# A change to a kernel

A Trainium2 kernel in Tile. Each change is traced through the code before it is run; then its result is given, and at the end why.

## The inputs

From the reference program:

~~~python
kernel_name = 'mk_gnn_ffn_d4_gnn_r16_cf23c2'
~~~

The reference program's inputs, by name, type and shape:

~~~text
x: float32 [625, 512]
src: int32 [10000]
dst: int32 [10000]
edge_weight: float32 [10000]
L0_gnn_W: float32 [512, 512]
L0_gnn_b: float32 [512]
L0_ffn_ln1_g: float32 [512]
L0_ffn_ln1_b: float32 [512]
L0_ffn_Wq: float32 [512, 512]
L0_ffn_bq: float32 [512]
L0_ffn_Wk: float32 [512, 512]
L0_ffn_bk: float32 [512]
L0_ffn_Wv: float32 [512, 512]
L0_ffn_bv: float32 [512]
L0_ffn_Wo: float32 [512, 512]
L0_ffn_bo: float32 [512]
L0_ffn_gate_W: float32 [512, 8]
L0_ffn_gate_b: float32 [8]
L0_ffn_W1: float32 [8, 512, 2048]
L0_ffn_b1: float32 [8, 2048]
L0_ffn_W2: float32 [8, 2048, 512]
L0_ffn_b2: float32 [8, 512]
L1_gnn_W: float32 [512, 512]
L1_gnn_b: float32 [512]
L1_ffn_ln_g: float32 [512]
L1_ffn_ln_b: float32 [512]
L1_ffn_wg_group: float32 [512, 4]
L1_ffn_wg_inner: float32 [4, 512, 8]
L1_ffn_W1: float32 [4, 8, 512, 128]
L1_ffn_b1: float32 [4, 8, 128]
L1_ffn_W2: float32 [4, 8, 128, 512]
L1_ffn_b2: float32 [4, 8, 512]
L1_ffn_gln_g: float32 [4, 512]
L1_ffn_gln_b: float32 [4, 512]
L2_gnn_gate_W: float32 [512, 4]
L2_gnn_gate_b: float32 [4]
L2_gnn_Wl: float32 [4, 2, 512, 512]
L2_gnn_bl: float32 [4, 2, 512]
L2_gnn_Wr: float32 [4, 2, 512, 512]
L2_ffn_W_ih: float32 [4, 2048, 512]
L2_ffn_W_hh: float32 [4, 2048, 512]
L2_ffn_b_ih: float32 [4, 2048]
L2_ffn_b_hh: float32 [4, 2048]
L2_ffn_W_sel: float32 [4, 1536]
L2_ffn_b_sel: float32 [4]
L3_gnn_W1: float32 [512, 1024]
L3_gnn_b1: float32 [1024]
L3_gnn_W2: float32 [1024, 512]
L3_gnn_b2: float32 [512]
L3_ffn_pos_w: float32 [512, 1, 3]
L3_ffn_pos_b: float32 [512]
L3_ffn_qkv_w: float32 [1536, 512]
L3_ffn_qkv_b: float32 [1536]
L3_ffn_wo_w: float32 [512, 512]
L3_ffn_wo_b: float32 [512]
~~~

## The kernel

This version passes the check below. Parts that the changes do not touch are left out, as marked.

~~~python
from contextlib import ExitStack
import concourse.bass as bass
import concourse.tile as tile
from concourse import mybir
from concourse.bass import ds
from concourse._compat import with_exitstack
F32 = mybir.dt.float32
F16 = mybir.dt.float16
BF16 = mybir.dt.bfloat16
I32 = mybir.dt.int32
U32 = mybir.dt.uint32
AF = mybir.ActivationFunctionType
# ... lines 13 to 15 left out
PSUM = bass.MemoryType.PSUM
DRAM = bass.MemoryType.DRAM
N, D, P, NT = 625, 512, 125, 5
KC = D // 128
HALVES = ((0, 313), (313, 312))
EDGES = 10000
EC = EDGES // P
EPS = 1e-5
NEG = -3.0e38
FAR = -1.0e30
HEADS = 8
# ... lines 27 to 31 left out
class Ctx:
    def __init__(self, tc, ins, out, stack):
# ... lines 34 to 37 left out
        self.dram = pool("scratch", 1, space=DRAM)
        self.stack, self.mid = stack, None
        self.open_mid("right")
        part = self.keep.tile([128, 1], F32, name="part")
        nc.gpsimd.iota(part, pattern=[[0, 1]], base=0, channel_multiplier=1,
                       allow_small_or_imprecise_dtypes=True)
        self.ident = self.keep.tile([128, 128], F32, name="ident")
        nc.vector.tensor_scalar(self.ident, self.iota[:, :128], part, None, op0=ALU.is_equal)
# ... lines 46 to 51 left out
    def open_mid(self, side):
# ... lines 53 to 56 left out
        self.small = pool("small", 2)
# ... lines 58 to 61 left out
    def weight(self, src, a):
        t = self.weights.tile([128, 2048], F32, name="w")
        v = t.rearrange("p (a b) -> p a b", a=a)
        self.nc.sync.dma_start(v, src)
        return v
    def row_bcast(self, pool, src, n, name, bufs=None):
        t = pool.tile([128, n], F32, name=name, **({"bufs": bufs} if bufs else {}))
        self.nc.scalar.dma_start(t, bass.AP(tensor=src.tensor, offset=src.offset, ap=[[0, 128], [1, n]]))
        return t
    def columns(self, pool, ps, src, n, name):
        rows = self.small.tile([128, 128], F32, name="rows")
        self.nc.scalar.dma_start(rows[:n], src)
        return self.flip(pool, ps, rows, n, name)
    def flip(self, pool, ps, rows, n, name):
        pt = ps.tile([128, 512], F32, name="pt")
        self.nc.tensor.transpose(pt[:, :n], rows[:n], self.ident[:n, :n])
        t = pool.tile([128, n], F32, name=name)
        self.nc.vector.tensor_copy(t, pt[:, :n])
        return t
    def rsqrt(self, out, v, shape):
        nc = self.nc
        s = self.small.tile(shape, F32, name="rs_s", tag=f"rs_s{shape[-1]}")
        nc.scalar.activation(s, v, AF.Sqrt)
        nc.vector.reciprocal(out, s)
        nc.vector.tensor_mul(s, out, out)
# ... lines 87 to 109 stand in the diff
            pt = ps.tile([128, 512], F32, name="pt")
            for k in range(KC):
                nc.tensor.transpose(pt[:, k * P:(k + 1) * P], src[:, t, k * 128:(k + 1) * 128],
                                    self.ident[:P, :P])
            self.copy(t, dst[:, :, t * P:(t + 1) * P], pt[:, :KC * P].rearrange("p (k n) -> p k n", k=KC))
    def copy(self, turn, dst, src):
        if turn % 2:
            self.nc.scalar.copy(dst, src)
        else:
            self.nc.vector.tensor_copy(dst, src)
    def top8(self, values, n, pool):
        nc = self.nc
        mx = pool.tile([P, n, 8], F32, name="top_v")
        at = pool.tile([P, n, 8], U32, name="top_i")
        for i in range(n):
            nc.vector.max(mx[:, i], values[:, i])
            nc.vector.max_index(at[:, i], mx[:, i], values[:, i])
        atf = pool.tile([P, n, 8], F32, name="top_f")
        nc.vector.tensor_copy(atf, at)
        return mx, atf
    def one_hot(self, out, atf, i, weight, n):
        nc = self.nc
        cols = self.iota[:P, None, :8].to_broadcast([P, n, 8])
        nc.vector.tensor_tensor(out, cols, atf[:, :, i:i + 1].to_broadcast([P, n, 8]), ALU.is_equal)
        nc.vector.tensor_tensor(out, out, weight.to_broadcast([P, n, 8]), ALU.mult)
# ... lines 135 to 142 left out
    def aggregate_T(self, ps, dst, m, h):
        for f in range(KC):
            for i, (n0, w) in enumerate(HALVES):
                pa = ps.tile([128, 512], F32, name="pa")
                for s in range(NT):
                    self.nc.tensor.matmul(pa[:, :w], h[:, s, f * 128:(f + 1) * 128], m[:, s, n0:n0 + w],
                                          start=s == 0, stop=s == NT - 1)
                self.copy(i, dst[:, f, n0:n0 + w], pa[:, :w])
    def linear(self, out, xT, t, w, start=True, stop=True):
        k_n = w.shape[1]
        for k in range(k_n):
            self.nc.tensor.matmul(out, xT[:, k, t * P:(t + 1) * P], w[:, k, :],
                                  start=start and k == 0, stop=stop and k == k_n - 1)
    def linear_T(self, out, xT, n0, w, wt, c, start=True, stop=True):
        k_n = wt.shape[1]
# ... lines 158 to 213 stand in the diff
    with ExitStack() as st:
        E = st.enter_context
        pool = E(tc.tile_pool(name="g", bufs=1))
        hot = E(tc.tile_pool(name="g_hot", bufs=4))
        pse = E(tc.tile_pool(name="g_ps", bufs=1, space=PSUM))
        ps = E(tc.tile_pool(name="g_ps2", bufs=1, space=PSUM))
        src = pool.tile([P, 2, EC], I32, name="edge_i")
        nc.sync.dma_start(src[:, 0], I["src"].rearrange("(p c) -> p c", p=P))
        nc.sync.dma_start(src[:, 1], I["dst"].rearrange("(p c) -> p c", p=P))
        ew = pool.tile([P, EC], F32, name="edge_w")
        nc.sync.dma_start(ew, I["edge_weight"].rearrange("(p c) -> p c", p=P))
        ef = pool.tile([P, 2, EC], F32, name="edge_f")
        nc.vector.tensor_copy(ef, src)
        iota = pool.tile([P, N], F16, name="iota16")
        nc.vector.tensor_copy(iota, C.iota[:P])
        part = pool.tile([P, 3, EC], F32, name="part")
        short = pool.tile([P, EC], BF16, name="short")
        for k in range(3):
            nc.vector.tensor_copy(short, ew)
            nc.vector.tensor_copy(part[:, k], short)
            if k < 2:
                nc.vector.tensor_sub(ew, ew, part[:, k])
        count = pool.tile([P, NT, N], F32, name="count")
        weighted = pool.tile([P, NT, N], F32, name="weighted")
        def edge_pass(dst, columns, between):
            wide = [pse.tile([P, W0], F32, name=f"wide{t}") for t in range(NT)]
            rest = [pse.tile([P, 4, 128], F32, name=f"rest{i}") for i in range(2)]
            for c in range(EC):
                hs = hot.tile([P, N], BF16, name="hot_src")
                nc.vector.tensor_scalar(hs, iota, ef[:, 0, c:c + 1], None, op0=ALU.is_equal)
                moving = columns(c)
                for t in range(NT):
                    for k, hd in enumerate(moving):
                        first, last = c == 0 and k == 0, c == EC - 1 and k == len(moving) - 1
                        nc.tensor.matmul(wide[t], hs[:, t * P:(t + 1) * P], hd[:, :W0], start=first, stop=last)
                        nc.tensor.matmul(rest[t // 4][:, t % 4, :W1], hs[:, t * P:(t + 1) * P], hd[:, W0:],
                                         start=first and t % 4 == 0, stop=last, skip_group_check=True)
                if between and c % 5 in (1, 3):
                    between.pop(0)()
            for t in range(NT):
                C.copy(t, dst[:, t, :W0], wide[t])
                C.copy(t + 1, dst[:, t, W0:], rest[t // 4][:, t % 4, :W1])
        def hot_dst(c, k=None):
            hd = hot.tile([P, N], BF16, name="hot_dst", tag=f"hot_dst{k}")
            if k is None:
                nc.vector.tensor_scalar(hd, iota, ef[:, 1, c:c + 1], None, op0=ALU.is_equal)
            else:
                nc.vector.tensor_scalar(hd, iota, ef[:, 1, c:c + 1], part[:, k, c:c + 1],
                                        op0=ALU.is_equal, op1=ALU.mult)
            return hd
        edge_pass(count, lambda c: [hot_dst(c)], [])
        T = lambda shape, name: pool.tile(shape, F32, name=name)
# ... lines 266 to 268 left out
        xn, h = T([P, NT, D], "xn"), T([P, NT, D], "h")
        xT = T([128, KC, N], "xT")
        w = C.weight(I["L0_gnn_WT"].rearrange("(k p) n -> p k n", p=128), KC)
        bias = C.row_bcast(pool, I["L0_gnn_b"], D, "bias")
        todo = []
        do = todo.append
# ... lines 275 to 278 left out
        def targets(n0, w_):
            pr = ps.tile([128, 512], F32, name="pt")
            for s in range(NT):
                nc.tensor.matmul(pr[:P, :w_], C.ones[:P, :P], count[:, s, n0:n0 + w_],
                                 start=s == 0, stop=s == NT - 1)
            nc.vector.tensor_copy(drow[:, n0:n0 + w_], pr[:P, :w_])
# ... lines 285 to 296 left out
        def source_row(t):
            if t == 0:
                nc.vector.tensor_mul(ssq, scol, scol)
            dg = C.small.tile([P, P], F32, name="junk")
            nc.vector.tensor_scalar(dg, C.ident[:P, :P], scol[:, t:t + 1], None, op0=ALU.mult)
            pr = ps.tile([128, 512], F32, name="pt")
# ... lines 303 to 307 left out
        def target_col():
            for t in range(NT):
                junk = C.small.tile([P, P], F32, name="junk")
                nc.vector.scalar_tensor_tensor(junk, C.ident[:P, :P], 1.0, trow[:, t * P:(t + 1) * P],
                                               op0=ALU.mult, op1=ALU.mult, accum_out=tcol[:, t:t + 1])
# ... lines 313 to 317 left out
        def turn(t):
            pt = ps.tile([128, 512], F32, name="pt")
            for k in range(KC):
                nc.tensor.transpose(pt[:, k * P:(k + 1) * P], xn[:, t, k * 128:(k + 1) * 128], C.ident[:P, :P])
            nc.scalar.copy(xT[:, :, t * P:(t + 1) * P], pt[:, :KC * P].rearrange("p (k n) -> p k n", k=KC))
        def hidden(t):
            ph = ps.tile([128, 512], F32, name="pt")
            C.linear(ph[:P], xT, t, w)
            nc.vector.tensor_add(h[:, t], ph[:P], bias[:P])
        def layer(t):
            po = ps.tile([128, 512], F32, name="pt")
            C.aggregate(po[:P], m0, t, h)
            nc.vector.scalar_tensor_tensor(C.x[:, t], po[:P], 0.0, C.x[:, t], op0=ALU.max, op1=ALU.add)
        each = lambda f: [do(lambda f=f, t=t: f(t)) for t in range(NT)]
        do(lambda: C.layernorm(xn, C.x))
# ... lines 333 to 338 left out
        do(lambda: [targets(n0, w_) for n0, w_ in HALVES])
# ... lines 340 to 349 left out
def L0_ffn(C):
    nc, tc, I = C.nc, C.tc, C.ins
    E8, FF = 8, 2048
    W = lambda name: I["L0_ffn_" + name]
    with ExitStack() as st:
        E = st.enter_context
        pool = E(tc.tile_pool(name="a", bufs=1))
        xn = pool.tile([P, NT, D], F32, name="xn")
        ring = E(tc.tile_pool(name="a_w", bufs=RING))
        parts = [(e, q, n) for e in range(E8) for q in range(4) for n in ("W1", "W2")]
        loaded = {}
        def load(upto):
            for key in parts[len(loaded):upto]:
                e, q, n = key
                src = W(n)[e, :, q * 512:(q + 1) * 512] if n == "W1" else W(n)[e, q * 512:(q + 1) * 512, :]
                w = ring.tile([128, KC, 512], F32, name="ring")
                nc.sync.dma_start(w, src.rearrange("(k p) n -> p k n", p=128))
                loaded[key] = w
        load(RING)
        C.layernorm(xn, C.x)
# ... lines 370 to 382 stand in the diff
                    for c in range(KC):
                        for n0, n in HALVES:
                            pq = ps.tile([128, 512], F32, name="pq")
                            C.linear_T(pq[:, :n], xT, n0, n, wt, c)
                            nc.scalar.activation(dst[:, c, n0:n0 + n], pq[:, :n], AF.Identity,
                                                 bias=col[:, c:c + 1])
                wt = C.weight(W("Wv").rearrange("(k p) n -> p k n", p=128), KC)
                bv = C.row_bcast(pool, W("bv"), D, "bias", 2)
                for t in range(NT):
# ... lines 392 to 409 stand in the diff
        most = pool.tile([1, 1], I32, name="most")
        with ExitStack() as st2:
            E2 = st2.enter_context
            rpool = E2(tc.tile_pool(name="a_r", bufs=1))
            R = lambda shape, name: rpool.tile(shape, F32, name=name)
            slots = R([P, E8 * SLOTS], "slots")
            nc.gpsimd.iota(slots, pattern=[[1, E8 * SLOTS]], base=0, channel_multiplier=0,
                           allow_small_or_imprecise_dtypes=True)
            place = R([128, E8], "place")
            nc.gpsimd.iota(place, pattern=[[SLOTS, E8]], base=0, channel_multiplier=1,
                           allow_small_or_imprecise_dtypes=True)
# ... lines 421 to 427 left out
            with tc.tile_pool(name="a_ps3", bufs=2, space=PSUM) as ps:
                C.feature_major(ps, tT, t_tok)
                gw = pool.tile([128, KC, E8], F32, name="gw")
                nc.scalar.dma_start(gw, W("gate_W").rearrange("(k p) e -> p k e", p=128))
                gb = C.row_bcast(pool, W("gate_b"), E8, "gb")
                pg = ps.tile([P, NT, E8], F32, name="pg", bufs=1)
                for t in range(NT):
                    C.linear(pg[:, t], tT, t, gw)
                pr = pool.tile([P, NT, E8], F32, name="probs")
                nc.vector.tensor_tensor(pr, pg, gb[:P, None, :].to_broadcast([P, NT, E8]), ALU.add)
                mx = pool.tile([P, NT], F32, name="gmax")
                nc.vector.reduce_max(mx, pr, axis=AX.X)
                nc.vector.tensor_tensor(pr, pr, mx[:, :, None].to_broadcast([P, NT, E8]), ALU.subtract)
                nc.scalar.activation(pr, pr, AF.Exp)
                nc.vector.reduce_sum(mx, pr, axis=AX.X)
                nc.vector.reciprocal(mx, mx)
                nc.vector.tensor_tensor(pr, pr, mx[:, :, None].to_broadcast([P, NT, E8]), ALU.mult)
# ... lines 445 to 447 left out
                nc.vector.tensor_tensor(oh, cols, tf[:, :, 0:1].to_broadcast([P, NT, E8]), ALU.is_equal)
# ... lines 449 to 457 left out
                nc.vector.tensor_scalar(late, rk, float(SLOTS), None, op0=ALU.is_ge)
                nc.vector.scalar_tensor_tensor(slot, tf[:, :, 0], float(SLOTS), rk, op0=ALU.mult, op1=ALU.add)
                nc.vector.scalar_tensor_tensor(slot, late, float(2 * E8 * SLOTS), slot, op0=ALU.mult, op1=ALU.add)
# ... lines 461 to 464 left out
                nc.vector.tensor_mul(mx, gv, late)
                nc.vector.tensor_tensor(sel, oh, mx[:, :, None].to_broadcast([P, NT, E8]), ALU.mult)
                for t in range(NT):
                    nc.vector.tensor_scalar(G[:, t], slots, slot[:, t:t + 1], None, op0=ALU.is_equal)
                for h in range(E8 * SLOTS // 512):
                    for k in range(KC):
                        pt = ps.tile([128, 512], F32, name="pt")
                        for t in range(NT):
                            nc.tensor.matmul(pt, t_tok[:, t, k * 128:(k + 1) * 128], G[:, t, h * 512:(h + 1) * 512],
                                             start=t == 0, stop=t == NT - 1)
                        C.copy(k, xg[:, k, h * 512:(h + 1) * 512], pt)
                for t in range(NT):
                    dg = C.small.tile([P, P], F32, name="junk")
                    nc.vector.tensor_scalar(dg, C.ident[:P, :P], slot[:, t:t + 1], None, op0=ALU.mult)
                    pt = ps.tile([128, 512], F32, name="pt")
                    nc.tensor.matmul(pt[:, :P], C.ones[:P], dg, start=True, stop=True)
                    nc.vector.tensor_copy(srow[:, t * P:(t + 1) * P], pt[:, :P])
                b1 = C.columns(pool, ps, W("b1").rearrange("e (c p) -> (e c) p", p=128), 128, "b1")
            work = E2(tc.tile_pool(name="a_work", bufs=2))
            ps_h = E2(tc.tile_pool(name="a_ps_h", bufs=2, space=PSUM))
            ps_y = E2(tc.tile_pool(name="a_ps_y", bufs=1, space=PSUM))
            ps_o = E2(tc.tile_pool(name="a_ps_o", bufs=1, space=PSUM))
            acc = [ps_o.tile([P, D], F32, name=f"eo{t}") for t in range(NT)]
            state = {}
# ... lines 489 to 501 left out
            def second(e, q):
                load(parts.index((e, q, "W2")) + 1 + RING)
                hid, w2 = state[e, q], loaded[e, q, "W2"]
                if q == 0:
                    state[e] = ps_y.tile([128, D], F32, name="y")
# ... lines 507 to 534 left out
def L0_late(C, pool, tT, sel):
    nc, tc = C.nc, C.tc
    E8 = 8
    W = lambda name: C.ins["L0_ffn_" + name]
    with ExitStack() as st:
        E = st.enter_context
        pool = E(tc.tile_pool(name="al", bufs=1))
        out = pool.tile([P, NT, D], F32, name="out")
        with tc.tile_pool(name="al_ps", bufs=2, space=PSUM) as ps:
# ... lines 544 to 546 left out
            for t in range(NT):
                pt = ps.tile([128, 512], F32, name="pt")
                nc.tensor.transpose(pt[:E8, :P], sel[:, t], C.ident[:P, :P])
                nc.vector.tensor_copy(selT[:, t], pt[:E8, :P])
                po = ps.tile([P, D], F32, name="po")
# ... lines 552 to 556 left out
        ps_o = E(tc.tile_pool(name="al_ps_o", bufs=1, space=PSUM))
        for e in range(E8):
            acc = [ps_o.tile([P, D], F32, name=f"eo{t}") for t in range(NT)]
            for q in range(4):
                w1 = C.weight(W("W1")[e, :, q * 512:(q + 1) * 512].rearrange("(k p) n -> p k n", p=128), KC)
                w2 = C.weight(W("W2")[e, q * 512:(q + 1) * 512, :].rearrange("(k p) n -> p k n", p=128), KC)
                for c in range(4):
                    f = q * 4 + c
                    hid = hid_pool.tile([128, N], F32, name="hid")
                    for n0, n in HALVES:
                        ph = ps_h.tile([128, 512], F32, name="ph")
                        C.linear_T(ph[:, :n], tT, n0, n, w1, c)
                        nc.scalar.activation(hid[:, n0:n0 + n], ph[:, :n], AF.Gelu_apprx_tanh,
                                             bias=b1[:, e * 16 + f:e * 16 + f + 1])
# ... lines 571 to 578 left out
def L1_gnn(C):
    nc, tc, I = C.nc, C.tc, C.ins
    with ExitStack() as st:
        E = st.enter_context
        pool = E(tc.tile_pool(name="b", bufs=1))
        ps = E(tc.tile_pool(name="b_ps", bufs=2, space=PSUM))
        m = C.load_graph(pool, "weighted")
        xn = pool.tile([P, NT, D], F32, name="xn")
# ... lines 587 to 590 left out
        bias = C.row_bcast(pool, I["L1_gnn_b"], D, "bias")
# ... lines 592 to 596 left out
        for t in range(NT):
            po = ps.tile([P, D], F32, name="ph")
# ... lines 599 to 603 left out
def L1_ffn(C):
    nc, tc, I = C.nc, C.tc, C.ins
    G, EX, NG = 4, 8, 5
    W = lambda name: I["L1_ffn_" + name]
    with ExitStack() as st:
        E = st.enter_context
# ... lines 610 to 617 left out
        with tc.tile_pool(name="c_ps", bufs=2, space=PSUM) as ps:
# ... lines 619 to 661 left out
        with tc.tile_pool(name="c_ps1", bufs=2, space=PSUM) as ps:
            for t in range(NT):
                pt = ps.tile([128, 512], F32, name="pt")
# ... lines 665 to 667 left out
            for t in range(NT):
                po = ps.tile([P, D], F32, name="po")
# ... lines 670 to 672 left out
        rows = E(tc.tile_pool(name="c_rows", bufs=2))
# ... lines 674 to 676 left out
        ps_o = E(tc.tile_pool(name="c_ps_o", bufs=1, space=PSUM))
        state = {}
        def first(g, ex):
# ... lines 680 to 687 left out
            src = gates[32 * g + ex:32 * g + ex + 1, :]
            nc.sync.dma_start(iw, bass.AP(tensor=src.tensor, offset=src.offset, ap=[[0, 128], [1, N]]))
            hid = hid_pool.tile([128, N], F32, name="hid")
            for n0, w in HALVES:
                ph = ps_h.tile([128, 512], F32, name="ph")
                C.linear_T(ph[:, :w], zT, n0, w, w1[:, ex % 4], 0)
                nc.scalar.activation(hid[:, n0:n0 + w], ph[:, :w], AF.Relu,
                                     bias=b1[:, g * EX + ex:g * EX + ex + 1])
                nc.vector.tensor_mul(hid[:, n0:n0 + w], hid[:, n0:n0 + w], iw[:, n0:n0 + w])
            state[g, ex] = hid, w2[:, ex % 4]
        def second(g, ex):
            hid, w2 = state[g, ex]
            if ex == 0:
                state[g] = [ps_o.tile([P, D], F32, name=f"acc{t}") for t in range(NT)]
# ... lines 702 to 708 left out
        def norm(g):
            gg = C.row_bcast(rows, W("gln_g")[g], D, "gln_g")
            moe = rows.tile([P, NT, D], F32, name="moe")
            st_ = C.small.tile([P, NT, 6], F32, name="ln_st")
            mv = C.small.tile([P, NT, 2], F32, name="ln_mv")
# ... lines 714 to 727 left out
        for i, step in enumerate(steps):
# ... lines 729 to 732 left out
def L2_gnn(C):
    nc, tc, I = C.nc, C.tc, C.ins
    EX = 4
    W = lambda name: I["L2_gnn_" + name]
    with ExitStack() as st:
        E = st.enter_context
        pool = E(tc.tile_pool(name="d", bufs=1))
        m = C.load_graph(pool, "mean")
        xn = pool.tile([P, NT, D], F32, name="xn")
# ... lines 742 to 744 left out
        with tc.tile_pool(name="d_ps", bufs=2, space=PSUM) as ps:
# ... lines 746 to 771 left out
        work = E(tc.tile_pool(name="d_work", bufs=2))
        ps_h = E(tc.tile_pool(name="d_ps_h", bufs=3, space=PSUM))
        ps_o = E(tc.tile_pool(name="d_ps_o", bufs=4, space=PSUM))
        for e in range(EX):
            wl, wr = (C.weight(W(n)[e, 0].rearrange("(k p) n -> p k n", p=128), KC) for n in ("Wl", "Wr"))
            hT = work.tile([128, KC, N], F32, name="hT")
            for c in range(KC):
                for n0, w in HALVES:
# ... lines 780 to 782 left out
                    nc.scalar.activation(hT[:, c, n0:n0 + w], ph[:, :w], AF.Relu,
                                         bias=bl[:, e * 8 + c:e * 8 + c + 1])
# ... lines 785 to 787 left out
            for t in range(NT):
                po = ps_o.tile([P, D], F32, name="po")
                C.linear(po, hT, t, wl)
                C.copy(t, hw[:, t], po)
            for t in range(NT):
                po = ps_o.tile([P, D], F32, name="po")
# ... lines 794 to 799 left out
def L2_ffn(C):
    nc, tc, I = C.nc, C.tc, C.ins
    S = 4
    W = lambda name: I["L2_ffn_" + name]
# ... lines 804 to 806 left out
    with ExitStack() as st:
        E = st.enter_context
        st1 = E(ExitStack())
        pool = st1.enter_context(tc.tile_pool(name="e", bufs=1))
        wo = [pool.tile([128, KC, D], F32, name="wo0")]
# ... lines 812 to 818 left out
        def split(raw, e, g):
            part = lambda i: wp[e][:, :, i, g]
# ... lines 821 to 824 left out
        with ExitStack() as st2:
            E2 = st2.enter_context
            p2 = E2(tc.tile_pool(name="e_in", bufs=1))
            ps = E2(tc.tile_pool(name="e_ps", bufs=2, space=PSUM))
            xT = p2.tile([128, KC, N], F32, name="xT")
            xn = p2.tile([P, NT, D], F32, name="xn", tag="gates", bufs=2)
# ... lines 831 to 843 left out
            pt = ps.tile([128, 512], F32, name="pt")
            for s in range(4):
                nc.tensor.transpose(pt[:, s * 16:s * 16 + 16], b[:, 0, s::4], C.ident[:16, :16])
            bias = p2.tile([128, 64], F32, name="bias")
# ... lines 848 to 851 left out
            src = W("b_sel")
            nc.scalar.dma_start(bsel[:, :S], bass.AP(tensor=src.tensor, offset=src.offset, ap=[[0, 128], [1, S]]))
            for t in range(NT):
                pt = ps.tile([128, 512], F32, name="pt")
# ... lines 856 to 890 left out
        with ExitStack() as st2:
            E2 = st2.enter_context
            pool = E2(tc.tile_pool(name="e2", bufs=1))
            wp.append(pool.tile([128, KC, 3, 3, D], BF16, name="wp3"))
            wo += [pool.tile([128, KC, D], F32, name=f"wo{e}") for e in range(1, S)]
            with tc.tile_pool(name="e_raw", bufs=2, side="right") as praw:
# ... lines 897 to 901 left out
            state = E2(tc.tile_pool(name="e_state", bufs=1))
            with tc.tile_pool(name="e_ps2", bufs=1, space=PSUM) as ps:
# ... lines 904 to 907 left out
        with tc.tile_pool(name="e_ps3", bufs=2, space=PSUM) as ps:
            for t in range(NT):
                pt = ps.tile([P, D], F32, name="pt")
# ... lines 911 to 914 left out
def recurrence(C, pool, ps, wp, wo, wsel, gx, xs, hist):
    nc, tc = C.nc, C.tc
    S = 4
# ... lines 918 to 933 left out
    po = ps.tile([128, 128], F32, name="po")
# ... lines 935 to 941 left out
    one = C.ones[0:1, 0:1]
# ... lines 943 to 955 left out
    with tc.tile_critical():
        with nc.Block() as block:
            @block.sync
            def _(sync):
# ... lines 960 to 964 left out
            def _(pe):
                with pe.Fori(0, N):
# ... lines 967 to 982 left out
                    def gates(e):
                        for s in range(KC):
                            for i in range(3):
# ... lines 986 to 989 left out
                                if s == i == 0:
                                    pe.sem_clear(every)
                                    pe.sem_inc(sem["st"])
# ... lines 993 to 1009 left out
            def _(act):
# ... lines 1011 to 1019 left out
            def _(dve):
                wait = lambda k: dve.wait_ge(sem[k], 1)
                for b in range(BLOCKS):
# ... lines 1023 to 1031 left out
                    with dve.Fori(0, STEPS) as u:
# ... lines 1033 to 1037 left out
                        dve.tensor_tensor(res, hT, hb[:, :, 0], ALU.subtract).then_inc(sem["r"])
                        dve.tensor_tensor(hb[:, :, GAP], hT, hb[:, :, 0], ALU.subtract).then_inc(sem["r"])
                        dve.wait_ge(sem["r"], 2)
                        dve.tensor_tensor(hb[:, :, 2 * GAP], res, hb[:, :, GAP], ALU.subtract).then_inc(sem["hb"])
                        wait("st").then_inc(sem["st"], -1)
# ... lines 1043 to 1054 left out
                        dve.transpose(col[:, 12:, :32], po.rearrange("p (r s) -> p s r", s=4)).then_inc(sem["to"])
                        wait("fig")
                        dve.tensor_tensor(prod, sfi, cg, ALU.mult).then_inc(sem["pr"])
                        wait("to")
                        dve.tensor_tensor(go, col[:, 12:, 0], col[:, 12:, 3 * GAP], ALU.add).then_inc(sem["ao"])
                        wait("pr")
                        dve.tensor_tensor(cg[:, 0], prod[:, 0], prod[:, 1], ALU.add).then_inc(sem["c"])
                        wait("so")
                        dve.tensor_tensor(wso, wsel[:, 0], so[:, :, None].to_broadcast([128, KC, 8]), ALU.mult
                                          ).then_inc(sem["ws"])
                        wait("th")
                        dve.tensor_tensor(hT, th, so, ALU.mult).then_inc(sem["h"])
# ... lines 1067 to 1075 left out
def L3_gnn(C):
    nc, tc, I = C.nc, C.tc, C.ins
    W = lambda name: I["L3_gnn_" + name]
    K2 = 8
    with ExitStack() as st:
        E = st.enter_context
        pool = E(tc.tile_pool(name="f", bufs=1))
        ps = E(tc.tile_pool(name="f_ps", bufs=2, space=PSUM))
        m = C.load_graph(pool, "sym")
        xn = pool.tile([P, NT, D], F32, name="xn")
        C.layernorm(xn, C.x)
        aT = pool.tile([128, KC, N], F32, name="aT")
        C.aggregate_T(ps, aT, m, xn)
        b1 = C.columns(pool, ps, W("b1").rearrange("(c p) -> c p", p=128), K2, "b1")
        b2 = C.row_bcast(pool, W("b2"), D, "b2")
        hT = pool.tile([128, K2, N], F32, name="hT")
        for j in range(2):
            w1 = C.weight(W("W1")[:, j * 512:(j + 1) * 512].rearrange("(k p) n -> p k n", p=128), KC)
            for c in range(4):
                for n0, w in HALVES:
                    ph = ps.tile([128, 512], F32, name="pa")
                    C.linear_T(ph[:, :w], aT, n0, w, w1, c)
                    nc.scalar.activation(hT[:, j * 4 + c, n0:n0 + w], ph[:, :w], AF.Relu,
                                         bias=b1[:, j * 4 + c:j * 4 + c + 1])
        w2 = [C.weight(W("W2")[j * 512:(j + 1) * 512, :].rearrange("(k p) n -> p k n", p=128), KC) for j in range(2)]
        hw = pool.tile([P, NT, D], F32, name="hw")
        for t in range(NT):
            po = ps.tile([P, D], F32, name="po")
            C.linear(po, hT[:, 0:4], t, w2[0], stop=False)
            C.linear(po, hT[:, 4:8], t, w2[1], start=False)
            C.copy(t, hw[:, t], po)
        for t in range(NT):
            po = ps.tile([P, D], F32, name="po")
            C.aggregate(po, m, t, hw)
            y = pool.tile([P, D], F32, name="y", bufs=2)
            nc.vector.tensor_add(y, po, b2[:P])
            nc.vector.scalar_tensor_tensor(C.x[:, t], y, 0.0, C.x[:, t], op0=ALU.max, op1=ALU.add)
def L3_ffn(C):
    nc, tc, I = C.nc, C.tc, C.ins
    W = lambda name: I["L3_ffn_" + name]
    with ExitStack() as st:
        E = st.enter_context
        pool = E(tc.tile_pool(name="h", bufs=1))
# ... lines 1119 to 1134 stand in the diff
                nc.vector.scalar_tensor_tensor(y[:, 1:], x[:, :N - 1], pw[:, k, 0:1], y[:, 1:],
# ... lines 1136 to 1142 stand in the diff
                for c in range(KC):
                    for n0, n in HALVES:
                        pq = ps.tile([128, 512], F32, name="pq")
                        C.linear_T(pq[:, :n], yT, n0, n, w, c)
                        nc.scalar.activation(dst[:, c, n0:n0 + n], pq[:, :n], AF.Identity,
                                             bias=col[:, j * 4 + c:j * 4 + c + 1])
            w = C.weight(W("qkv_wT")[:, 1024:1536].rearrange("(k p) n -> p k n", p=128), KC)
            bv = C.row_bcast(pool, W("qkv_b")[1024:1536], D, "bv")
            for t in range(NT):
# ... lines 1152 to 1175 stand in the diff
    put = lambda name, v: a.__setitem__(name, np.ascontiguousarray(v))
    def gates(name):
        v = a.pop(name)
        v = v.reshape(4, 4, D, *v.shape[2:])
        return np.stack([v[:, 0], v[:, 1], v[:, 3], v[:, 2]], axis=1).reshape(4, 4 * D, *v.shape[3:])
    put("L0_gnn_WT", a.pop("L0_gnn_W").T)
    put("L3_ffn_qkv_wT", a.pop("L3_ffn_qkv_w").T)
    put("L3_ffn_wo_wT", a.pop("L3_ffn_wo_w").T)
    put("L3_ffn_pos_w", a.pop("L3_ffn_pos_w").reshape(D, 3))
    put("L2_ffn_WihT", gates("L2_ffn_W_ih").transpose(0, 2, 1))
    put("L2_ffn_WhhT", gates("L2_ffn_W_hh").reshape(4, 4 * D, KC, 128).transpose(3, 0, 2, 1))
    put("L2_ffn_b_ih", gates("L2_ffn_b_ih").reshape(64, 128))
    put("L2_ffn_b_hh", gates("L2_ffn_b_hh").reshape(64, 128))
    w = a.pop("L2_ffn_W_sel").T
# ... lines 1190 to 1205 left out
~~~

## The check

Each version is built for the chip and then run in the instruction-level simulator with its race detector on. The run must end, and the outputs must be finite and agree with the reference within bounds. A version can fail by a data race, a semaphore race, a deadlock, NaN or inf, wrong values, a read of memory that it has not written, or a refusal by the build. The simulator fills memory that was never written with NaN and refuses most reads of bytes that still belong to an earlier tile. Tile gives a tile its slot at its first write; tiles of one tag take their slots in the order in which the code first writes them, while other ready work may be reordered; a deadlock over slots is found when the kernel is built.

## Change 1, to the kernel above

~~~diff
--- before.py
+++ after.py
@@ -87,23 +87,26 @@
         nc.vector.tensor_mul(s, s, v)
         nc.vector.tensor_scalar(s, s, -0.5, 1.5, op0=ALU.mult, op1=ALU.add)
         nc.vector.tensor_mul(out, out, s)
-    def layernorm(self, dst, src, g=None, b=None):
+    def layernorm(self, dst, src, g=None, b=None, st=None):
         nc = self.nc
-        st = self.small.tile([P, NT, 6], F32, name="ln_st")
         mv = self.small.tile([P, NT, 2], F32, name="ln_mv")
+        if st is None:
+            st = self.small.tile([P, NT, 6], F32, name="ln_st")
+            for t in range(NT):
+                nc.vector.bn_stats(st[:, t], src[:, t])
         for t in range(NT):
-            nc.vector.bn_stats(st[:, t], src[:, t])
             nc.vector.bn_aggr(mv[:, t], st[:, t])
         v = self.small.tile([P, NT], F32, name="ln_v")
         nc.vector.tensor_scalar_add(v, mv[:, :, 1], EPS)
         r = self.small.tile([P, NT], F32, name="ln_r")
         self.rsqrt(r, v, [P, NT])
         for t in range(NT):
-            nc.vector.tensor_scalar(dst[:, t], src[:, t], mv[:, t, 0:1], r[:, t:t + 1],
-                                    op0=ALU.subtract, op1=ALU.mult)
-            if g is not None:
-                nc.gpsimd.tensor_mul(dst[:, t], dst[:, t], g[:P])
-                nc.gpsimd.tensor_add(dst[:, t], dst[:, t], b[:P])
+            if g is None:
+                nc.vector.tensor_scalar(dst[:, t], src[:, t], mv[:, t, 0:1], r[:, t:t + 1],
+                                        op0=ALU.subtract, op1=ALU.mult)
+            else:
+                nc.vector.scalar_tensor_tensor(dst[:, t], src[:, t], mv[:, t, 0:1], g[:P], op0=ALU.subtract, op1=ALU.mult)
+                nc.vector.scalar_tensor_tensor(dst[:, t], dst[:, t], r[:, t:t + 1], b[:P], op0=ALU.mult, op1=ALU.add)
     def feature_major(self, ps, dst, src):
         nc = self.nc
         for t in range(NT):
@@ -158,56 +161,113 @@
         for k in range(k_n):
             self.nc.tensor.matmul(out, wt[:, k, c * 128:(c + 1) * 128], xT[:, k, n0:n0 + w],
                                   start=start and k == 0, stop=stop and k == k_n - 1)
-    def attention(self, qT, kT, v, oT, scale, topk):
+    def attention(self, qT, kT, v, wo, scale, topk, finish):
         nc, tc = self.nc, self.tc
+        PAIRS = HEADS // 2
+        turns = [(t, c) for t in range(NT) for c in range(PAIRS)]
         with ExitStack() as st:
             E = st.enter_context
             work = E(tc.tile_pool(name="att", bufs=2))
-            stat = E(tc.tile_pool(name="att_stat", bufs=4))
-            ps_s = E(tc.tile_pool(name="att_ps_s", bufs=2, space=PSUM))
-            ps_t = E(tc.tile_pool(name="att_ps_t", bufs=1, space=PSUM))
-            ps_o = E(tc.tile_pool(name="att_ps_o", bufs=2, space=PSUM))
-            for h in range(HEADS):
-                c, r = h // 2, (h % 2) * 64
-                pT = work.tile([P, NT, N], F32, name="pT")
-                for t in range(NT):
-                    s = ps_s.tile([P, 1024], F32, name="s")
-                    for n0, w in ((0, 512), (512, N - 512)):
-                        nc.tensor.matmul(s[:, n0:n0 + w], qT[r:r + 64, c, t * P:(t + 1) * P],
-                                         kT[r:r + 64, c, n0:n0 + w], start=True, stop=True)
-                    m8 = stat.tile([P, 8], F32, name="m8")
-                    nc.vector.max(m8, s[:, :N])
-                    nm = stat.tile([P, 1], F32, name="nm")
-                    nc.vector.tensor_scalar_mul(nm, m8[:, 0:1], -scale)
-                    p = work.tile([P, N], F32, name="p")
-                    tot = stat.tile([P, 1], F32, name="tot")
+            stat = E(tc.tile_pool(name="att_stat", bufs=3))
+            ps = E(tc.tile_pool(name="att_ps", bufs=1, space=PSUM))
+            scores = [ps.tile([P, 1024], F32, name=f"s{i}") for i in range(3)]
+            rest_o = ps.tile([128, 512], F32, name="rest_o")
+            o = rest_o[:, 256:256 + P]
+            state = {}
+            def qk(i):
+                t, c = turns[i]
+                for a, b in ((0, 512), (512, N)):
+                    for x in range(2):
+                        nc.tensor.matmul(scores[(2 * i + x) % 3][:, a:b], qT[64 * x:64 * x + 64, c, t * P:(t + 1) * P],
+                                         kT[64 * x:64 * x + 64, c, a:b], start=True, stop=True)
+            def softmax(i):
+                sc = [scores[(2 * i + x) % 3][:, :N] for x in range(2)]
+                m8 = stat.tile([P, 2, 8], F32, name="m8")
+                nm = stat.tile([P, 2], F32, name="nm")
+                tot = stat.tile([P, 2], F32, name="tot")
+                rt = stat.tile([P, 2], F32, name="rt")
+                p = work.tile([P, 2, N], F32, name="p")
+                for x in range(2):
+                    nc.vector.max(m8[:, x], sc[x])
+                nc.vector.tensor_scalar_mul(nm, m8[:, :, 0], -scale)
+                for x in range(2):
+                    nc.scalar.activation(p[:, x], sc[x], AF.Exp, bias=nm[:, x:x + 1], scale=scale,
+                                         **({} if topk else {"accum_out": tot[:, x:x + 1]}))
+                yield
+                if topk:
+                    n8 = stat.tile([P, 2, 8], F32, name="n8")
+                    rest = work.tile([P, 2, N], F32, name="rest")
+                    for x in range(2):
+                        nc.vector.match_replace(rest[:, x], m8[:, x], sc[x], NEG)
+                    for x in range(2):
+                        nc.vector.max(n8[:, x], rest[:, x])
+                    for x in range(2):
+                        nc.vector.match_replace(rest[:, x], n8[:, x], rest[:, x], NEG)
+                    for x in range(2):
+                        nc.vector.scalar_tensor_tensor(p[:, x], rest[:, x], NEG, p[:, x], op0=ALU.is_equal,
+                                                       op1=ALU.mult, accum_out=tot[:, x:x + 1])
+                nc.vector.reciprocal(rt, tot)
+                for x in range(2):
+                    if topk or x:
+                        nc.scalar.activation(p[:, x], p[:, x], AF.Copy, scale=rt[:, x:x + 1])
+                    else:
+                        nc.vector.tensor_scalar(p[:, x], p[:, x], rt[:, x:x + 1], None, op0=ALU.mult)
+                state[i] = p
+                yield
+            def transposes(i, x):
+                if not x:
+                    state[i] = state[i], work.tile([P, 2, NT, P], F32, name="pT")
+                p, pT = state[i]
+                pt = ps.tile([P, 512], F32, name="ptr")
+                for k in range(NT):
+                    nc.tensor.transpose(pt[:, k * P:(k + 1) * P] if k < 4 else rest_o[:P, x * 128:x * 128 + P],
+                                        p[:, x, k * P:(k + 1) * P], self.ident[:P, :P])
+                nc.scalar.copy(pT[:, x, :4], pt[:, :4 * P].rearrange("p (k n) -> p k n", k=4))
+                if x:
+                    dst, src = pT[:, :, 4], rest_o[:P, :256].rearrange("p (x n) -> p x n", x=2)[:, :, :P]
                     if topk:
-                        nc.scalar.activation(p, s[:, :N], AF.Exp, bias=nm, scale=scale)
-                        rest = work.tile([P, N], F32, name="rest")
-                        nc.vector.match_replace(rest, m8, s[:, :N], NEG)
-                        n8 = stat.tile([P, 8], F32, name="n8")
-                        nc.vector.max(n8, rest)
-                        nc.vector.match_replace(rest, n8, rest, NEG)
-                        nc.vector.scalar_tensor_tensor(p, rest, NEG, p, op0=ALU.is_equal, op1=ALU.mult,
-                                                       accum_out=tot)
+                        nc.scalar.copy(dst, src)
                     else:
-                        nc.scalar.activation(p, s[:, :N], AF.Exp, bias=nm, scale=scale, accum_out=tot)
-                    rt = stat.tile([P, 1], F32, name="rt")
-                    nc.vector.reciprocal(rt, tot)
-                    nc.gpsimd.tensor_scalar(p, p, rt, None, op0=ALU.mult)
-                    pt = ps_t.tile([P, 2, 512], F32, name="ptr")
-                    for k in range(NT):
-                        nc.tensor.transpose(pt[:, k // 4, (k % 4) * P:(k % 4 + 1) * P],
-                                            p[:, k * P:(k + 1) * P], self.ident[:P, :P])
-                    nc.scalar.copy(pT[:, 0:4, t * P:(t + 1) * P],
-                                   pt[:, 0, :4 * P].rearrange("p (k n) -> p k n", k=4))
-                    nc.vector.tensor_copy(pT[:, 4, t * P:(t + 1) * P], pt[:, 1, :P])
-                for i, (n0, w) in enumerate(HALVES):
-                    o = ps_o.tile([128, 512], F32, name="o")
-                    for k in range(NT):
-                        nc.tensor.matmul(o[r:r + 64, :w], v[:, k, h * 64:(h + 1) * 64], pT[:, k, n0:n0 + w],
+                        nc.vector.tensor_copy(dst, src)
+            def pv(i):
+                t, c = turns[i]
+                _, pT = state.pop(i)
+                if c == 0:
+                    state["oT"] = work.tile([128, PAIRS, P], F32, name="oT")
+                oT = state["oT"]
+                for k in range(NT):
+                    for x in range(2):
+                        h = 2 * c + x
+                        nc.tensor.matmul(o[64 * x:64 * x + 64], v[:, k, h * 64:(h + 1) * 64], pT[:, x, k],
                                          start=k == 0, stop=k == NT - 1)
-                    self.copy(i, oT[r:r + 64, c, n0:n0 + w], o[r:r + 64, :w])
+                if topk:
+                    nc.scalar.copy(oT[:, c], o)
+                else:
+                    nc.vector.tensor_copy(oT[:, c], o)
+                if c == PAIRS - 1:
+                    out = [scores[half][:P, 768:1024] for half in range(2)]
+                    for half in range(2):
+                        for k in range(PAIRS):
+                            nc.tensor.matmul(out[half], oT[:, k], wo[:, k, half * 256:(half + 1) * 256],
+                                             start=k == 0, stop=k == PAIRS - 1)
+                    state["late"] = t, out
+            n = len(turns)
+            qk(0)
+            for i in range(n + 3):
+                late = state.pop("late", None)
+                step = softmax(i) if i < n else iter((0, 0))
+                next(step)
+                if late:
+                    finish(*late)
+                if 1 <= i <= n:
+                    transposes(i - 1, 0)
+                if 2 <= i <= n + 1:
+                    pv(i - 2)
+                if 1 <= i <= n:
+                    transposes(i - 1, 1)
+                next(step)
+                if i + 1 < n:
+                    qk(i + 1)
 def graph_and_L0_gnn(C):
     nc, tc, I = C.nc, C.tc, C.ins
     W0, W1 = 512, N - 512
@@ -370,13 +430,15 @@
         t_tok = pool.tile([P, NT, D], F32, name="t_tok")
         with ExitStack() as st2:
             apool = st2.enter_context(tc.tile_pool(name="aa", bufs=1))
-            oT = apool.tile([128, KC, N], F32, name="oT")
             qT = apool.tile([128, KC, N], F32, name="qT")
             kT = apool.tile([128, KC, N], F32, name="kT")
             v = apool.tile([P, NT, D], F32, name="v")
             with tc.tile_pool(name="a_ps", bufs=2, space=PSUM) as ps:
                 xT = apool.tile([128, KC, N], F32, name="xT")
                 C.feature_major(ps, xT, xn)
+                bo = C.row_bcast(pool, W("bo"), D, "bias", 2)
+                for t in range(NT):
+                    nc.gpsimd.tensor_add(xn[:, t], xn[:, t], bo[:P])
                 for dst, w, b in ((qT, "Wq", "bq"), (kT, "Wk", "bk")):
                     wt = C.weight(W(w).rearrange("(k p) n -> p k n", p=128), KC)
                     col = C.columns(pool, ps, W(b).rearrange("(c p) -> c p", p=128), KC, "col_" + b)
@@ -392,18 +454,17 @@
                     pv = ps.tile([P, D], F32, name="pv")
                     C.linear(pv, xT, t, wt)
                     nc.vector.tensor_add(v[:, t], pv, bv[:P])
-            C.attention(qT, kT, v, oT, 1.0 / 8.0, False)
-            with tc.tile_pool(name="a_ps2", bufs=2, space=PSUM) as ps:
-                wt = C.weight(W("Wo").rearrange("(k p) n -> p k n", p=128), KC)
-                bo = C.row_bcast(pool, W("bo"), D, "bias", 2)
-                for t in range(NT):
-                    po = ps.tile([P, D], F32, name="po")
-                    C.linear(po, oT, t, wt)
-                    nc.gpsimd.tensor_add(xn[:, t], xn[:, t], bo[:P])
-                    nc.vector.tensor_add(xn[:, t], xn[:, t], po)
-                g = C.row_bcast(pool, W("ln1_g"), D, "ln_g")
-                b = C.row_bcast(pool, W("ln1_b"), D, "ln_b")
-                C.layernorm(t_tok, xn, g, b)
+            wt = C.weight(W("Wo").rearrange("(k p) n -> p k n", p=128), KC)
+            g = C.row_bcast(pool, W("ln1_g"), D, "ln_g")
+            b = C.row_bcast(pool, W("ln1_b"), D, "ln_b")
+            st_ = C.small.tile([P, NT, 6], F32, name="ln_st")
+            def finish(t, out):
+                for half in range(2):
+                    part = xn[:, t, half * 256:(half + 1) * 256]
+                    nc.vector.tensor_add(part, part, out[half])
+                nc.vector.bn_stats(st_[:, t], xn[:, t])
+            C.attention(qT, kT, v, wt, 1.0 / 8.0, False, finish)
+            C.layernorm(t_tok, xn, g, b, st_)
         tT = pool.tile([128, KC, N], F32, name="tT")
         sel = pool.tile([P, NT, E8], F32, name="sel")
         late = pool.tile([P, NT], F32, name="late")
@@ -1119,16 +1180,19 @@
         qT = pool.tile([128, KC, N], F32, name="qT")
         kT = pool.tile([128, KC, N], F32, name="kT")
         v = pool.tile([P, NT, D], F32, name="v")
-        oT = pool.tile([128, KC, N], F32, name="oT")
         with tc.tile_pool(name="h_ps", bufs=2, space=PSUM) as ps:
             xn = pool.tile([P, NT, D], F32, name="xn")
             C.layernorm(xn, C.x)
+            bo = C.row_bcast(pool, W("wo_b"), D, "bo")
+            for t in range(NT):
+                nc.gpsimd.tensor_add(C.x[:, t], C.x[:, t], bo[:P])
             xT = pool.tile([128, KC, N], F32, name="xT")
             C.feature_major(ps, xT, xn)
             pw = pool.tile([128, KC, 3], F32, name="pw")
             nc.scalar.dma_start(pw, W("pos_w").rearrange("(k p) c -> p k c", p=128))
             pb = C.columns(pool, ps, W("pos_b").rearrange("(k p) -> k p", p=128), KC, "pb")
             yT = pool.tile([128, KC, N], F32, name="yT")
+            nc.vector.tensor_scalar_add(pw[:, :, 1], pw[:, :, 1], 1.0)
             for k in range(KC):
                 y, x = yT[:, k], xT[:, k]
                 nc.vector.tensor_scalar(y, x, pw[:, k, 1:2], pb[:, k:k + 1], op0=ALU.mult, op1=ALU.add)
@@ -1136,7 +1200,6 @@
                                                op0=ALU.mult, op1=ALU.add)
                 nc.vector.scalar_tensor_tensor(y[:, :N - 1], x[:, 1:], pw[:, k, 2:3], y[:, :N - 1],
                                                op0=ALU.mult, op1=ALU.add)
-                nc.gpsimd.tensor_add(y, y, x)
             col = C.columns(pool, ps, W("qkv_b")[0:1024].rearrange("(c p) -> c p", p=128), 8, "col")
             for j, dst in enumerate((qT, kT)):
                 w = C.weight(W("qkv_wT")[:, j * 512:(j + 1) * 512].rearrange("(k p) n -> p k n", p=128), KC)
@@ -1152,24 +1215,20 @@
                 pv = ps.tile([P, D], F32, name="pv")
                 C.linear(pv, yT, t, w)
                 nc.vector.tensor_add(v[:, t], pv, bv[:P])
-        C.attention(qT, kT, v, oT, float(D) ** -0.5, True)
-        with tc.tile_pool(name="h_ps2", bufs=2, space=PSUM) as ps:
-            w = C.weight(W("wo_wT").rearrange("(k p) n -> p k n", p=128), KC)
-            bo = C.row_bcast(pool, W("wo_b"), D, "bo")
-            for t in range(NT):
-                po = ps.tile([P, D], F32, name="po")
-                C.linear(po, oT, t, w)
-                nc.gpsimd.tensor_add(C.x[:, t], C.x[:, t], bo[:P])
-                nc.vector.tensor_add(C.x[:, t], C.x[:, t], po)
+        w = C.weight(W("wo_wT").rearrange("(k p) n -> p k n", p=128), KC)
+        rows = C.out.rearrange("(t p) d -> t p d", p=P)
+        def finish(t, out):
+            for half in range(2):
+                part = C.x[:, t, half * 256:(half + 1) * 256]
+                nc.vector.tensor_add(part, part, out[half])
+            nc.sync.dma_start(rows[t], C.x[:, t])
+        C.attention(qT, kT, v, w, float(D) ** -0.5, True, finish)
 PHASES = [graph_and_L0_gnn, L0_ffn, L1_gnn, L1_ffn, L2_gnn, L2_ffn, L3_gnn, L3_ffn]
 @with_exitstack
 def kernel_body(ctx: ExitStack, tc: tile.TileContext, ins, out: bass.AP):
     C = Ctx(tc, ins, out, ctx)
     for phase in PHASES:
         phase(C)
-    rows = out.rearrange("(t p) d -> t p d", p=P)
-    for t in range(NT):
-        tc.nc.sync.dma_start(rows[t], C.x[:, t])
 def laid_out(inputs):
     import numpy as np
     a = {k: np.asarray(v) for k, v in inputs.items()}
~~~

### Trace

1. The diff, in order.
- `layernorm`: optional `st`. The gpsimd mul/add for `g`, `b` becomes two DVE `scalar_tensor_tensor`.
- `attention`: rewritten as 20 turns (t, c) with head pairs. PSUM tiles are `s0..s2`, `rest_o` and `ptr`. SBUF tags are `p`, `pT`, `rest`, `oT` and the stats. The output projection moves inside, with a `finish` callback.
- `L0_ffn`: whole-size `oT` goes. The `bo` add, `Wo`, `g`, `b` move before attention, and `st_` is new.
- `L3_ffn`: `bo` is added early, `pw[:, :, 1]` gets +1, the gpsimd `y + x` add goes, and output DMAs move into `finish`.
- `kernel_body`: final DMAs removed.

2. `layernorm` maths. Old: (x−m)·r, then ·g, +b. New: (x−m)·g into `dst`, then ·r + b. These agree. `mv[:, t, 0:1]` and `r[:, t:t+1]` are [125,1] scalars, and `g[:P]`, `b[:P]` are [125,512]. All start at partition 0, so both SBUF inputs share a quadrant. With `st` given, who writes it? `finish` writes `st_[:, t]` for t = 0..4, if it is called five times (step 8). `ln_st` is requested by nothing between, since attention takes nothing from `C.small`.

3. PSUM space. `[P, 1024]` F32 is 4096 B, two banks. Three of them make 6, `rest_o` is 1, `ptr` with bufs=1 is 1: total 8. The old attention used 4+2+2 = 8, and both callers close `a_ps`/`h_ps` first. It fits. In SBUF, `work` is 2·(5000+5000+2000) = 24000 B for L0 and 34000 B for L3. Before, it was 30000 and 35000, and the outer `oT` of 10000 B goes too. Growth is negative.

4. Score rotation. qk(0) writes s0, s1. qk(1) writes s2, s0. qk(2) writes s1, s2. qk(3) writes s0, s1. Does qk(i+1) destroy scores still wanted? It takes (2i+2)%3, the tile free of turn i, and (2i+3)%3 = 2i%3, turn i's x=0 tile. The last reader of that is the `match_replace` after the first yield (or the Exp in L0). `next(step)` runs the second part before `qk(i + 1)` in the code, so the write is a tracked write-after-read. For i=19, `i + 1 < n` is false. No score is lost.

5. Row tiles. x=0 contracts partitions 0–63, x=1 64–127, which are different row tiles. The Trainium skill's PSUM page warns that two of these must not write one bank together. In one qk, they write different tiles, hence different banks. Across turns, s0 goes from x=0 (turn 0) to x=1 (turn 1), but DVE and ACT reads of s0 lie between, and the second write waits for those reads, which waited for the first write. The hazard does not arise.

6. The shared `rest_o` bank. Columns 0..124 and 128..252 take the fifth transposes, and 256..380 take `o`. Order in a middle trip i=5: transposes(4,0), pv(3), transposes(4,1). Could a transpose's clear of the bank's bits break the `o` accumulation? All ten matmuls of pv stand between the two transposes in code. They are in one tile and one bank, so queue order holds, and the group is closed when the next clear comes. Only bits are cleared, not the data of column 0..124 that waits for its copy at x=1. Inside pv, `start=k == 0` for x=0 writes partitions 0–63, and for x=1 64–127. The zero region is bank × written quadrants, so x=1's start clears quadrants 2 and 3 only. The interleaved sums survive. These are column tiles, allowed in the same bank. A group check that ignores partitions would object, but nothing printed shows one of that kind.

7. Shapes of transposes and pv. `ptr` columns k·125 reach 500. The copy fills `pT[:, x, :4]` as [125,4,125]. At x=1, `rest_o[:P, :256]` viewed as x=2, n=128, cut to 125, reads exactly the written columns into `pT[:, :, 4]`. `v[:, k, h*64:...]` is [125,64] and `pT[:, x, k]` is [125,125] with keys on partitions: output [64,125]. `o` is read on all 128 partitions, all written. Head 2c+x lands at rows 64x of `oT[:, c]`, matching the old c = h//2, r layout.

8. Projection. At c=3, `out[half]` is `scores[half][:P, 768:1024]`, in the second bank of s0 and s1, beside scores 512..624. For t=0, pv(3) runs in trip i=5. Softmax(5) uses s1, s2, and its second part in L3 still reads s1 afterwards. The out matmul's start clears bits but keeps columns 512..624, so `match_replace` reads sound data. Engine overlap on that bank is serialised within the tensor. qk(6) then writes s0, s1 columns 0..624, each a closed single-matmul group, leaving 768..1023 as data. Trip 6 pops `late` and finish(0) reads it before anything rewrites 768..1023. The last: pv(19) in trip 21 sets `late`, and trip 22 (the end of `range(n + 3)`) calls finish(4). Five calls, t = 0..4. Each out group is finished before the other half starts.

9. Slots. `p` has 2: in trip i, p(i) and p(i−1). p(i+1) takes p(i−1)'s slot, whose last readers are transposes(i−1,1), coded earlier. `pT`: pT(i−1) needs pT(i−3) free, read by pv(i−3) in the previous trip. `ptr` bufs=1: the x=1 tile waits for ACT's copy of x=0, which depends on nothing later. `oT` turns over once per t. Stats have 3. First-write order follows code order, with no cycle.

10. Softmax operands. `nm` from `m8[:, :, 0]` is [125,2], and each bias is one column. In L0 the Exp accumulates into `tot[:, x]`. In L3 `tot` comes from the masked multiply. Both columns are written before `reciprocal`. Is Copy with a [P,1] scale legal? ACTIVATE takes scale as a per-partition pointer, and bias stays immediate. The top-16 masking sequence is unchanged.

11. Callers. In L0, gpsimd's add to `xn` follows `feature_major`'s reads, and the residual is xn+bo+projection as before. `bias` still has two requests on two slots, `bo` then `bv`. `wt` holds Wo as [128,4,512], the `wo[:, k, ...]` expected. The weight pool's bufs are left out, but older weights are all consumed before. In L3, C.x+bo comes after layernorm's reads. pw₁+1 equals the removed `+ x`, and it is written before the k loop reads it. The output DMA follows both halves' adds and all five rows are issued. `C.out` is set, if at all, in lines 34–37, left out. `Ctx` already received `out`.

12. Weighing. Nothing traced leads to a race, stale byte or wrong sum. The riskiest access is the projection output kept at columns 768..1023 of live score tiles across qk. It is closed by `for a, b in ((0, 512), (512, N))`, which never reaches 768, and by `finish(*late)` one trip later. What remains is the unseen `self.out` and a stricter group check. The forecast is a pass.

Verdict before the run: it passes the check (chance of passing: 84 in 100).

### Result

The version passed the check.

## Why change 1 passed

A near version failed with a data race:

~~~text
PsumBankConflict: PSUM bank conflict (core 0): PE WRITE(scores_4807) and the earlier PE WRITE(scores_4807) both use PSUM bank 1, partitions 0-31, and nothing orders them: the earlier instruction is PE instruction #6588 and engine PE is only synchronized with PE instructions through #6586. PSUM collision: two Tensor Engine matmuls from different row tiles (stationary operands at SBUF partitions 64 and 0, tiling mode 64x128) write the same PSUM bank quadrant (partitions 0-124 and 0-124) without ordering. The PE array runs different row tiles of one tiling mode concurrently; on trn2 this is NRT error 1004 (PSUM_COLLISION) at 4 or more fp32 columns per matmul and silently wrong sums at 1-2 colum [cut]
~~~

From that version to this one (the hunks that bear on the fault; 5 others are left out):

~~~diff
--- before.py
+++ after.py
@@ -171,5 +171,5 @@
             stat = E(tc.tile_pool(name="att_stat", bufs=3))
             ps = E(tc.tile_pool(name="att_ps", bufs=1, space=PSUM))
-            scores = ps.tile([P, 4, 640], F32, name="scores")
+            scores = [ps.tile([P, 1024], F32, name=f"s{i}") for i in range(3)]
             rest_o = ps.tile([128, 512], F32, name="rest_o")
             o = rest_o[:, 256:256 + P]
@@ -177,16 +177,10 @@
             def qk(i):
                 t, c = turns[i]
-                cuts = []
-                for x in range(2):
-                    at = (i % 2 * 2 + x) * 640
-                    cut = 512 - at % 512
-                    cuts.append(((0, cut), (cut, N)))
-                for piece in range(2):
+                for a, b in ((0, 512), (512, N)):
                     for x in range(2):
-                        a, b = cuts[x][piece]
-                        nc.tensor.matmul(scores[:, i % 2 * 2 + x, a:b], qT[64 * x:64 * x + 64, c, t * P:(t + 1) * P],
+                        nc.tensor.matmul(scores[(2 * i + x) % 3][:, a:b], qT[64 * x:64 * x + 64, c, t * P:(t + 1) * P],
                                          kT[64 * x:64 * x + 64, c, a:b], start=True, stop=True)
             def softmax(i):
-                sc = [scores[:, i % 2 * 2 + x, :N] for x in range(2)]
+                sc = [scores[(2 * i + x) % 3][:, :N] for x in range(2)]
                 m8 = stat.tile([P, 2, 8], F32, name="m8")
                 nm = stat.tile([P, 2], F32, name="nm")
@@ -249,16 +246,27 @@
                     nc.vector.tensor_copy(oT[:, c], o)
                 if c == PAIRS - 1:
-                    finish(ps.tile([P, D], F32, name="ptr", bufs=2), t, oT)
+                    out = [scores[half][:P, 768:1024] for half in range(2)]
+                    for half in range(2):
+                        for k in range(PAIRS):
+                            nc.tensor.matmul(out[half], oT[:, k], wo[:, k, half * 256:(half + 1) * 256],
+                                             start=k == 0, stop=k == PAIRS - 1)
+                    state["late"] = t, out
             n = len(turns)
             qk(0)
-            for i in range(n + 2):
+            for i in range(n + 3):
+                late = state.pop("late", None)
+                step = softmax(i) if i < n else iter((0, 0))
+                next(step)
+                if late:
+                    finish(*late)
+                if 1 <= i <= n:
+                    transposes(i - 1, 0)
+                if 2 <= i <= n + 1:
+                    pv(i - 2)
+                if 1 <= i <= n:
+                    transposes(i - 1, 1)
+                next(step)
                 if i + 1 < n:
                     qk(i + 1)
-                if 1 <= i <= n:
-                    transposes(i - 1)
-                if i >= 2:
-                    pv(i - 2)
-                if i < n:
-                    softmax(i)
 def graph_and_L0_gnn(C):
     nc, tc, I = C.nc, C.tc, C.ins
~~~

The easiest place to break is `qk`, where the x=0 matmul contracts partitions 0–63 and the x=1 matmul 64–127. These are two row tiles. The PSUM skill page and the message both give the rule: different row tiles of one tiling mode must not write one bank quadrant without ordering.

In the near version, one tile `[P, 4, 640]` holds all the scores. At i=0, slot 0 begins at column 0 and slot 1 at 640, and the cuts are 512 and 384. Slot 1's first piece covers columns 640..1023, in bank 1. The next matmul, x=0's second piece, covers 512..624, also in bank 1. This fits "PSUM bank 1" and "SBUF partitions 64 and 0". That these are the i=0 matmuls is likely, since the message names no turn.

The passing version has `scores = [ps.tile([P, 1024], F32, name=f"s{i}") for i in range(3)]` with `(2 * i + x) % 3`. Each tile fills two whole banks, so the two heads of a turn never share one.

Across turns a tile does change row tile: s0 is x=0 in turn 0 and x=1 in turn 1. There `next(step)` stands before `qk(i + 1)`. The `max`, `Exp` and, in L3, `match_replace` reads of s0 therefore separate the two writes, and the second write waits for them.

On a chip. No chip run of this version is shown, and a pass in the simulator leaves that open.

The trace in hindsight. The forecast was right. Step 5 decided it: it names the row-tile rule, finds "different tiles, hence different banks" within one `qk`, and finds the DVE and ACT reads between turns. Step 4 supplies the rotation it needs. 

Step 12 ranked the projection columns 768..1023 as the riskiest access. The near run shows that the row tiles of step 5 were a real danger; it does not test step 12's ranking, because its projection went to a `ptr` tile and not to the score tiles.

The pass settles, for the build and simulator, step 6's doubt about a stricter group check and step 11's doubt about `C.out`. Step 11 rested on left-out lines for that attribute and for the weight pool's slots. Step 10's claim that Copy's bias stays immediate rested on no printed line.

To carry over. When a change places K=64 matmuls from SBUF partitions 0 and 64 in PSUM, compute the bank of every piece from its column offset. Check that the two row tiles share no bank quadrant unless a wait (here, for another engine's read) or an explicit drain orders the writes.
